# A change to a kernel

A Trainium2 kernel in raw Bass. Each change is traced through the code before it is run; then its result is given, and at the end why.

## The inputs

The reference program's inputs, by name, type and shape:

~~~text
x: float32 [16, 128, 128]
ctx_1024: float32 [16, 128, 128]
fside_BxSx4_0: float32 [16, 128, 4]
mask_Bx1x1xS2_ik0: int32 [16, 1, 1, 128]
g_xattn: float32 [2]
g_ffn: float32 [2]
L0_xattn_Wq: float32 [1024, 128]
L0_xattn_bq: float32 [1024]
L0_xattn_Wk: float32 [1024, 128]
L0_xattn_bk: float32 [1024]
L0_xattn_Wv: float32 [1024, 128]
L0_xattn_bv: float32 [1024]
L0_xattn_Wo: float32 [128, 1024]
L0_xattn_bo: float32 [128]
L0_xattn_Wg: float32 [16, 8]
L0_xattn_bg: float32 [16]
L0_ffn_router_prob: float32 [4, 256, 4]
L0_ffn_norm_w: float32 [128]
L0_ffn_norm_b: float32 [128]
L0_ffn_q_w: float32 [128, 128]
L0_ffn_q_b: float32 [128]
L0_ffn_k_w: float32 [128, 128]
L0_ffn_k_b: float32 [128]
L0_ffn_v_w: float32 [128, 128]
L0_ffn_v_b: float32 [128]
L0_ffn_o_w: float32 [128, 128]
L0_ffn_o_b: float32 [128]
L1_xattn_Wq: float32 [128, 128]
L1_xattn_bq: float32 [128]
L1_xattn_Wk: float32 [128, 128]
L1_xattn_bk: float32 [128]
L1_xattn_Wv: float32 [128, 128]
L1_xattn_bv: float32 [128]
L1_xattn_Wo: float32 [128, 128]
L1_xattn_bo: float32 [128]
L1_xattn_rel_emb: float32 [257, 16]
L1_ffn_router_w: float32 [8, 128]
L1_ffn_router_b: float32 [8]
L1_ffn_W: float32 [8, 128, 256]
L1_ffn_V: float32 [8, 128, 256]
L1_ffn_W_out: float32 [8, 256, 128]
~~~

## The kernel

This version passes the check below. Parts that the changes do not touch are left out, as marked.

~~~python
import math
from contextlib import ExitStack
import numpy as np
import concourse.bass as bass
from concourse import mybir
F32 = mybir.dt.float32
I32 = mybir.dt.int32
U32 = mybir.dt.uint32
ALU = mybir.AluOpType
ACT = mybir.ActivationFunctionType
AX = mybir.AxisListType
B, S, D = 16, 128, 128
NH, DK = 16, 64
# ... lines 14 to 26 left out
LAST = B - 1
def wait(eng, sem, value):
    if isinstance(value, int) and value <= 0:
        return
    eng.wait_ge(sem, value)
def over_batches(eng, body, tail=1):
    body(0, 0, 0, 0)
    body(1, 1, 1, 0)
    with eng.Fori(1, B // 2 - tail) as it:
        body(it * 2, 0, None, it)
        body(it * 2 + 1, 1, None, it)
    for b in range(B - 2 * tail, B):
        body(b, b % 2, b, b // 2)
class Stage:
    def __init__(self, sem, name, slots, width, nested):
        self.name = name
        self.NS = slots
        self.dh = width
        self.nested = nested
        self.s_S = sem(f"s_S_{name}")
        self.s_mx = sem(f"s_mx_{name}")
        self.s_exp = sem(f"s_exp_{name}")
        self.s_T = sem(f"s_T_{name}")
        self.s_Te = sem(f"s_Te_{name}")
        self.s_Of = sem(f"s_Of_{name}")
        self.s_Oe = sem(f"s_Oe_{name}")
        self.s_ot = sem(f"s_ot_{name}")
        self.s_ote = sem(f"s_ote_{name}")
        self.s_y = sem(f"s_y_{name}")
        self.s_ye = sem(f"s_ye_{name}")
# ... lines 57 to 62 stand in the diff
        self.s_mv = sem(f"s_mv_{name}")
        self.s_var = sem(f"s_var_{name}")
        self.s_rstd = sem(f"s_rstd_{name}")
        self.s_h = sem(f"s_h_{name}")
# ... lines 67 to 71 left out
        if nested:
# ... lines 73 to 75 left out
            self.s_var2 = sem(f"s_var2_{name}")
            self.s_rstd2 = sem(f"s_rstd2_{name}")
            self.s_xn = sem(f"s_xn_{name}")
# ... lines 79 to 92 stand in the diff
        def sb(name, shape, dt=F32):
            return ctx.enter_context(nc.sbuf_tensor(name, shape, dt))
        def sem(name):
            return ctx.enter_context(nc.semaphore(name))
        banks = {n: ctx.enter_context(nc.psum_tensor(n, [128, 512], F32))
                 for n in ("S0", "S1", "T0", "T1", "A0", "D0", "D1", "O0")}
        bS = [banks["S0"], banks["S1"]]
# ... lines 100 to 105 stand in the diff
        graw = sb("graw", [128, 4])
        mhalf = sb("mhalf", [128, 1])
        epst = sb("epst", [128, 1])
# ... lines 109 to 138 left out
        hS = [sb(f"hS{i}", [128, 128]) for i in range(2)]
        hTs = [sb(f"hTs{i}", [128, 128]) for i in range(2)]
        Pe = [sb(f"Pe{i}", [128, 4, 128]) for i in range(2)]
        PT = [sb(f"PT{i}", [128, 4, 128]) for i in range(2)]
# ... lines 143 to 155 left out
        s_S = sem("s_S"); s_mx = sem("s_mx"); s_exp = sem("s_exp"); s_P = sem("s_P")
        s_T = sem("s_T"); s_Te = sem("s_Te"); s_Of = sem("s_Of"); s_Oe = sem("s_Oe"); s_ot = sem("s_ot"); s_ote = sem("s_ote"); s_y = sem("s_y"); s_ye = sem("s_ye")
        s_qk = sem("s_qk"); s_qke = sem("s_qke"); s_ke = sem("s_ke"); s_G = sem("s_G"); s_Ge = sem("s_Ge")
        s_V = sem("s_V"); s_Ve = sem("s_Ve"); s_st = sem("s_st"); s_mv = sem("s_mv"); s_var = sem("s_var")
        s_rstd = sem("s_rstd"); s_h = sem("s_h"); s_ctx = [sem("s_ctx0"), sem("s_ctx1")]
# ... lines 161 to 164 left out
        NEST, REL = Stage(sem, "nest", 2, 16, True), Stage(sem, "rel", 4, 8, False)
# ... lines 166 to 169 left out
        for st in (NEST, REL):
# ... lines 171 to 177 left out
        BM = [unit(2 + i, [NH, 128]) for i in range(2)]
# ... lines 179 to 182 left out
        P4 = [kZ[1][:, 2 * i:2 * i + 2, :, :].rearrange("p a b k -> p (a b) k") for i in range(4)]
# ... lines 184 to 234 left out
        bAB = [(bS[0], bS[1]), (bT[0], bT[1])]
        bXT = [bA, bO]
        bY = [bG, bV]
        GD = 16 * 8
        block = ctx.enter_context(nc.Block())
        def vjob(b, i):
            return 2 + i if isinstance(b, int) and b < 0 else b * 5 + (6 + i)
        def xrow(n):
            return X[:, bass.ds(n, 1), :].rearrange("p a d -> p (a d)")
        def after(st, b, g, par, it):
            return (b, g + 1, par, it) if g < st.NS - 1 else (b + 1, 0, 1 - par, it + par)
        def small_pool(pool, st, before):
            def std(n, par, s_mv, s_var, s_rstd, mvt, r):
                pool.wait_ge(s_mv, n + 1)
                nc.gpsimd.tensor_tensor(r[:, par:par + 1], mvt[:, par, 1:2], epst[:], ALU.add).then_inc(s_var, 1)
                pool.wait_ge(s_var, n + 1)
                nc.gpsimd.tensor_tensor(r[:, par:par + 1], r[:, par:par + 1], mhalf[:], ALU.pow).then_inc(s_rstd, 1)
            def scale_norm(n, par):
                pool.wait_ge(st.s_xn, n + 1)
                nc.gpsimd.tensor_tensor(hS[par][:], hS[par][:], nw[:], ALU.mult).then_inc(st.s_xnw, 1)
                wait(pool, st.s_res, n * 2)
                nc.gpsimd.tensor_tensor(tmpx, h1[par], gates[:, 1:2].to_broadcast([128, 128]), ALU.mult).then_inc(st.s_xnw, 1)
                pool.wait_ge(st.s_xnw, n * 2 + 2)
                nc.gpsimd.tensor_tensor(hS[par][:], hS[par][:], nb[:], ALU.add).then_inc(st.s_h, 1)
                nc.gpsimd.tensor_tensor(tmpx, tmpx, gob, ALU.add).then_inc(st.s_res, 1)
                pool.wait_ge(st.s_res, n * 2 + 1)
                nc.gpsimd.tensor_tensor(xrow(n), xrow(n), tmpx, ALU.add).then_inc(st.s_res, 1)
            def keys(n, par):
                pool.wait_ge(st.s_qke, n + 1)
                wait(pool, st.s_S, (n - 1) * st.NS)
                heads = 4 * st.NS
# ... lines 266 to 272 stand in the diff
            pool.wait_ge(st.s_cst, 1)
            std1 = (st.s_mv, st.s_var, st.s_rstd, mv, rstd)
            if st.nested:
                std2 = (st.s_mv2, st.s_var2, st.s_rstd2, mv2, rstd2)
# ... lines 277 to 303 stand in the diff
                scale = D ** -0.5 if st.nested else st.dh ** -0.5
                nc.scalar.activation(q2[par], bA[:, 0:128], ACT.Identity, bias=st.bq[:], scale=scale)
                if not isinstance(n, int) or n >= 2:
                    act.wait_ge(st.s_kz, n - 1)
# ... lines 308 to 314 stand in the diff
                    at = st.at(g, par)
                    act.wait_ge(st.s_mx, u + 1)
                    if st.nested:
                        wait(act, st.s_T, u - 3)
                    wait(act, st.s_rs, u - 3)
                    for j in range(4):
                        src = bS[g % 2][:, 128 * j:128 * j + 128] if st.nested else P4[at][:, j, :]
# ... lines 322 to 330 stand in the diff
            dve.wait_ge(before, B)
            dve.wait_ge(st.s_w, 16 * (12 if st.nested else 11))
            link(V_.tensor_scalar(st.bq[:], st.bq[:], D ** -0.5 if st.nested else st.dh ** -0.5, None, ALU.mult))
            if st.nested:
# ... lines 335 to 343 left out
            def stats(n, par, src, six, out2, s_st, s_mv):
                V_.bn_stats(six[:, par, :], src).then_inc(s_st, 1)
# ... lines 346 to 348 left out
            def stats1(n, par):
                stats(n, par, xrow(n), st6, mv, st.s_st, st.s_mv)
            def norm1(n, par, dst, s_done):
                dve.wait_ge(st.s_rstd, n + 1)
                V_.tensor_scalar(dst, xrow(n), mv[:, par, 0:1], rstd[:, par:par + 1], ALU.subtract,
                                 ALU.mult).then_inc(s_done, 1)
            def inner_stats(n, par):
                if not isinstance(n, int) or n >= 2:
                    dve.wait_ge(st.s_res, (n - 1) * 2)
                norm1(n, par, h1[par], st.s_h1)
                dve.wait_ge(st.s_h1, n + 1)
                stats(n, par, h1[par], st62, mv2, st.s_st2, st.s_mv2)
# ... lines 361 to 367 stand in the diff
                dve.wait_ge(st.s_V, job + 1)
                V_.tensor_copy(hTs[par][:], bV[:, 0:128]).then_inc(st.s_Ve, 1)
            def evict_v(par, job):
                dve.wait_ge(st.s_V, job + 1)
                V_.tensor_tensor(V2[par], bV[:, 0:128], st.bv[:], ALU.add).then_inc(st.s_Ve, 1)
            def evict_o(b, g, par):
                while g < 0:
                    g += NS
                    b = b - 1
                    par = 1 - par
                at = st.at(g, par)
                dve.wait_ge(st.s_Of, b * NS + (g + 1))
                dve.wait_ge(st.s_rs, b * NS + (g + 1))
                w = 4 * st.dh
                V_.tensor_tensor(O2[:, w * g:w * g + w].rearrange("p (j d) -> p j d", j=4),
                                 bO[:, 0:w].rearrange("p (j d) -> p j d", j=4),
                                 rs[:, at, :].unsqueeze(2).to_broadcast([128, 4, st.dh]), ALU.mult).then_inc(st.s_Oe, 1)
            def evict_ot(n):
                dve.wait_ge(st.s_ot, n + 1)
                V_.tensor_copy(OT2, bY1[:, 0:128]).then_inc(st.s_ote, 1)
            def evict_y(n):
                dve.wait_ge(st.s_y, n + 1)
                if st.nested:
                    if not isinstance(n, int) or n >= 1:
# ... lines 392 to 395 left out
                    V_.tensor_tensor(xrow(n), xrow(n), tmpy, ALU.add).then_inc(st.s_x, 1)
                else:
                    V_.scalar_tensor_tensor(xrow(n), bY1[:, 0:128], gates[:, 2:3], xrow(n), ALU.mult,
                                            ALU.add).then_inc(st.s_ye, 1)
                    dve.wait_ge(st.s_ye, n + 1)
                    V_.tensor_tensor(xrow(n), xrow(n), st.bo[:], ALU.add).then_inc(st.s_x, 1)
            def invert(b, g, par):
                while g < 0:
# ... lines 404 to 406 left out
                at = st.at(g, par)
                dve.wait_ge(st.s_exp, b * NS + (g + 1))
                V_.reciprocal(rs[:, at, :], sums[:, at, :]).then_inc(st.s_rsr, 1)
                dve.wait_ge(st.s_rsr, b * NS + (g + 1))
                if st.nested:
                    reach = wide[:].rearrange("p (h d) -> p h d", d=st.dh)[:, 4 * g:4 * g + 4, 0]
                    V_.tensor_tensor(rs[:, at, :], rs[:, at, :], reach, ALU.mult).then_inc(st.s_rs, 1)
# ... lines 414 to 499 stand in the diff
                evict_o(B, -1, 0)
                evict_ot(LAST)
                evict_y(LAST)
            else:
                evict_o(B, -3, 0)
                evict_ot(B - 2)
                evict_o(B, -2, 0)
                evict_o(B, -1, 0)
                evict_y(B - 2)
                evict_ot(LAST)
                evict_y(LAST)
        def small_pe(pe, st, before):
# ... lines 512 to 514 left out
            def job_h(n, par, job):
                pe.wait_ge(st.s_h, n + 1)
                wait(pe, st.s_Ve, job)
                nc.tensor.transpose(bV[:, 0:128], hS[par][:], ident[:]).then_inc(st.s_V, 1)
            def source(par):
                return hTs[par] if st.nested else ctxS[par]
            def job_v(n, par, job):
                wait(pe, st.s_Ve, job)
                mm(bV[:, 0:128], source(par)[:], st.W[2][:]).then_inc(st.s_V, 1)
            def job_qk(n, par, hjob, half):
                pe.wait_ge(st.s_Ve, hjob + 1)
                if not st.nested:
                    pe.wait_ge(st.s_ctx[par], (half + 1) * 16)
                wait(pe, st.s_qke, n)
                mm(bA[:, 0:128], st.W[0][:], hTs[par][:])
                mm(bA[:, 128:256], st.W[1][:], source(par)[:]).then_inc(st.s_qk, 1)
            def job_s(b, g, par):
# ... lines 532 to 541 stand in the diff
                while g < 0:
                    g += NS
                    b = b - 1
# ... lines 545 to 553 stand in the diff
                    g += NS
                    b = b - 1
                    par = 1 - par
# ... lines 557 to 563 stand in the diff
                last.then_inc(st.s_Of, 1)
            def job_ot(n):
                pe.wait_ge(st.s_Oe, n * NS + NS)
                wait(pe, st.s_ye, n)
                nc.tensor.transpose(bY1[:, 0:128], O2, ident[:]).then_inc(st.s_ot, 1)
            def job_y(n):
                pe.wait_ge(st.s_ote, n + 1)
                mm(bY1[:, 0:128], OT2, st.W[3][:]).then_inc(st.s_y, 1)
            pe.wait_ge(before, B)
            pe.wait_ge(st.s_cst, 1)
# ... lines 574 to 606 stand in the diff
            job_pv(B, -2, 0)
            job_pv(B, -1, 0)
            if NS == 2:
                job_y(B - 2)
            job_ot(LAST)
            job_y(LAST)
# ... lines 613 to 629 left out
        def experts_pool(pool):
            pool.wait_ge(m_mv, 1)
            nc.gpsimd.tensor_scalar(rstd_all, mv_all[:, :, 1], EPS, None, ALU.add).then_inc(m_all, 1)
# ... lines 633 to 650 left out
        def experts_act(act):
            act.wait_ge(REL.s_x, B)
# ... lines 653 to 661 left out
        def evict_result(act, e):
            act.wait_ge(m_y, e + 1)
            wait(act, m_yd[e % 2], 16 * (e // 2))
            nc.scalar.copy(Ys[e % 2], bY[e % 2][:, 0:256]).then_inc(m_ye, 1)
        def experts_dve(dve, link):
            V_ = nc.vector
            dve.wait_ge(REL.s_x, B)
# ... lines 669 to 680 left out
            for n in range(B + 2):
# ... lines 682 to 687 left out
                if n >= 2:
                    dve.wait_ge(m_L, n - 1)
                    V_.tensor_tensor(logits[:, n - 2, :], bY[n % 2][:, 0:NE], rb, ALU.add).then_inc(m_Le, 1)
# ... lines 691 to 699 left out
            for k, one in enumerate((one0, one1)):
                link(V_.tensor_tensor(one, eid[:, k, :].unsqueeze(2).to_broadcast([128, B, NE]),
                                      iota8.unsqueeze(1).to_broadcast([128, B, NE]), ALU.is_equal))
            V_.tensor_tensor(cnt, one0, one1, ALU.add).then_inc(m_cnt, 1)
            V_.memset(base[:, 0, :], 0.0)
            dve.wait_ge(m_exp, 1)
            link(V_.tensor_scalar(weight[:, 0, :], gap, 1.0, None, ALU.add))
# ... lines 707 to 710 left out
            for n in range(1, B):
                link(V_.tensor_tensor(base[:, n, :], bS[1][:, NE * (n - 1):NE * n], base[:, n - 1, :], ALU.add))
            link(V_.tensor_tensor(pos, bS[0][:, 0:128].rearrange("p (n e) -> p n e", e=NE), base, ALU.add))
            for k, one in enumerate((one0, one1)):
                link(V_.tensor_tensor(picked, one, pos, ALU.mult))
                link(V_.tensor_reduce(place[:, k, :], picked, AX.X, ALU.add))
            link(V_.tensor_scalar(full, place, float(CAP), None, ALU.is_ge))
            link(V_.scalar_tensor_tensor(slot, eid, float(CAP), place, ALU.mult, ALU.add))
            link(V_.scalar_tensor_tensor(slot, full, float(16 * SLOTS), slot, ALU.mult, ALU.add))
            V_.tensor_copy(slot_u, slot).then_inc(m_slot, 1)
            link(V_.tensor_scalar(full, full, -1.0, 1.0, ALU.mult, ALU.add))
# ... lines 722 to 731 left out
            for n in range(B):
                dve.wait_ge(m_get[n // 4], 4 * 32)
                link(V_.scalar_tensor_tensor(X[:, n, :], Yg[:, 0, n, :], weight[:, 0, n:n + 1], X[:, n, :], ALU.mult, ALU.add))
                V_.scalar_tensor_tensor(X[:, n, :], Yg[:, 1, n, :], weight[:, 1, n:n + 1], X[:, n, :], ALU.mult,
                                        ALU.add).then_inc(m_x, 1)
        def experts_pe(pe):
            def mm(o, l, r, start=True, stop=True):
                return nc.tensor.matmul(o, l, r, start=start, stop=stop)
            pe.wait_ge(REL.s_x, B)
            pe.wait_ge(m_w, 16 * 7)
            for n in range(B + 1):
                if n < B:
                    pe.wait_ge(m_h, n + 1)
                    wait(pe, m_Te, n - 1)
                    nc.tensor.transpose(bXT[n % 2][:, 0:128], Hall[:, n, :], ident[:]).then_inc(m_T, 1)
# ... lines 747 to 752 left out
            mm(bS[0][:, 0:128], ustrict, both).then_inc(m_pre, 1)
            mm(bS[1][:, 0:128], ones, both).then_inc(m_pre, 1)
# ... lines 755 to 763 left out
            for e in range(NE):
                pe.wait_ge(m_xs[e], 16)
                wait(pe, m_xTe, e - 1)
                for t in range(2):
                    last = nc.tensor.transpose(bXT[e % 2][:, 128 * t:128 * t + 128], Xs[:, 2 * e + t, :], ident[:])
# ... lines 769 to 779 left out
        def _(sp):
            sp.dma_start(ident[:], A["ident"]).then_inc(s_ld, 16)
# ... lines 782 to 792 left out
            for st in (NEST, REL):
# ... lines 794 to 801 left out
            def load_ctx(n, par, known):
                if known is None or known >= 2:
                    wait(sp, s_V, vjob(n - 3, 3) + 1)
                sp.dma_start(ctxS[par][:], A["ctxT"][:, bass.ds(n, 1) if not isinstance(n, int) else slice(n, n + 1), :]
# ... lines 806 to 815 left out
            def body(b, par, known, it):
                spread(b, par, known)
                if known is None or known + 2 <= LAST:
                    load_ctx(b + 2, par, None if known is None else known + 2)
            over_batches(sp, body)
            sp.wait_ge(s_x1, B)
            sp.wait_ge(s_G, 4 * B)
            sp.dma_start(bias1, A["rel_bias"]).then_inc(REL.s_w, 16)
            sp.dma_start(mrow.bitcast(I32), A["mask"].partition_broadcast(128)).then_inc(REL.s_w, 16)
            if stop >= 4:
                for dst, name in ((We, "W_e"), (Ve, "V_e"), (Wout, "W_out"), (rwT, "rwT"), (ustrict, "ustrict")):
                    sp.dma_start(dst[:] if dst in (We, Ve, Wout) else dst, A[name]).then_inc(m_w, 16)
                for dst, name in ((rb, "rb"), (iota8, "iota8")):
# ... lines 829 to 835 stand in the diff
                             .rearrange("d a t -> d (a t)")).then_inc(REL.s_ctx[par], 16)
            if stop >= 3:
                rel_ctx(0, 0, 0)
                rel_ctx(1, 1, 1)
                def body(b, par, known, it):
                    if known is None or known + 2 <= LAST:
                        rel_ctx(b + 2, par, None if known is None else known + 2)
                over_batches(sp, body)
            if stop < 4:
                sp.wait_ge([None, s_x1, NEST.s_x, REL.s_x][stop], B)
# ... lines 846 to 850 left out
        def _(pool):
# ... lines 852 to 857 left out
            def prep(n, par):
                pool.wait_ge(s_mv, n + 1)
                nc.gpsimd.tensor_tensor(rstd[:, par:par + 1], mv[:, par, 1:2], epst[:], ALU.add).then_inc(s_var, 1)
# ... lines 861 to 864 left out
            def body(b, par, known, it):
                if known is None or known + 2 <= LAST:
                    prep(b + 2, par)
            over_batches(pool, body)
            if stop >= 2:
                small_pool(pool, NEST, s_x1)
            if stop >= 3:
                small_pool(pool, REL, NEST.s_x)
# ... lines 873 to 875 left out
        def _(act):
# ... lines 877 to 889 left out
            def evict_qk(b1, par, g):
                act.wait_ge(s_qk, b1 * 4 + (g + 1))
                for i in range(2):
                    t = 2 * g + i
                    last = nc.scalar.activation(qS[par][:, t, :], bA[:, 128 * i:128 * i + 128], ACT.Identity,
                                                bias=bq[:, t:t + 1], scale=DK ** -0.5)
                last.then_inc(s_qke, 1)
            def evict_g(b1, g):
                hg, half = g // 2, g % 2
                act.wait_ge(s_G, b1 * 4 + (g + 1))
                if not isinstance(b1, int) or b1 > 0:
                    wait(act, s_gd[hg], b1 * GD)
                nc.scalar.activation(Gc[hg][:, 4 * half:4 * half + 4, :].rearrange("p c m -> p (c m)"), bG[:, :],
                                     ACT.Identity, bias=bgp[:, hg:hg + 1]).then_inc(s_Ge, 1)
            act.wait_ge(s_wb, 1)
            for g in range(4):
                evict_g(0, g)
                evict_qk(0, 0, g)
            def body(b, par, known, it):
                for g in range(4):
                    u = b * 4 + g
                    act.wait_ge(s_mx, u + 1)
                    wait(act, s_T, u - 1)
                    for j in range(4):
                        last = nc.scalar.activation(Pe[g % 2][:, j, :], bS[g % 2][:, 128 * j:128 * j + 128], ACT.Exp,
                                                    bias=nmx[:, g % 2, j:j + 1])
                    last.then_inc(s_exp, 1)
                    if known != 0 or g > 0:
                        act.wait_ge(s_T, u)
                        wait(act, s_Of, u - 2)
                        nc.scalar.copy(PT[(g - 1) % 2][:].rearrange("p j q -> p (j q)"),
                                       bP[:, :]).then_inc(s_Te, 1)
                    if known is None or known < LAST:
                        evict_g(b + 1, g)
                        evict_qk(b + 1, 1 - par, g)
            over_batches(act, body)
            act.wait_ge(s_T, 4 * B)
            nc.scalar.copy(PT[1][:].rearrange("p j q -> p (j q)"), bP[:, :]).then_inc(s_Te, 1)
            if stop >= 2:
                small_act(act, NEST, s_x1)
            if stop >= 3:
                small_act(act, REL, NEST.s_x)
# ... lines 932 to 934 left out
        def _(dve):
# ... lines 936 to 948 left out
            link(V_.tensor_scalar(scl[:], scl[:], 1.0, None, ALU.add))
            link(V_.tensor_copy(valN[64:128], scl[64:128]))
            link(V_.tensor_tensor(valN[0:64], pn[0:64, 0], pn[0:64, 1], ALU.add))
# ... lines 952 to 955 left out
            link(V_.tensor_scalar(valM[64:128], valM[64:128], 1.0, None, ALU.add))
            link(V_.tensor_tensor(valM[0:64], rowM[0:64], valM[0:64], ALU.add))
# ... lines 958 to 972 left out
            with dve.Fori(0, B) as b:
# ... lines 974 to 976 left out
                V_.tensor_scalar(Kb, Eb, 100.0 / TWO_PI, phase[:, 0:1], ALU.mult, ALU.add).then_inc(s_redc, 1)
                dve.wait_ge(s_redc, b * 5 + 1)
                V_.tensor_scalar(Kb, Kb, ROUND, -ROUND, ALU.add, ALU.add).then_inc(s_redc, 1)
                V_.tensor_scalar(Eb, Eb, 100.0, None, ALU.mult).then_inc(s_redc, 1)
                dve.wait_ge(s_redc, b * 5 + 3)
                V_.scalar_tensor_tensor(Eb, Kb, -PI_HI, Eb, ALU.mult, ALU.add).then_inc(s_redc, 1)
                dve.wait_ge(s_redc, b * 5 + 4)
                V_.scalar_tensor_tensor(Eb, Kb, -PI_LO, Eb, ALU.mult, ALU.add).then_inc(s_redc, 1)
# ... lines 985 to 1002 left out
            def norm(n, par):
# ... lines 1004 to 1006 left out
                V_.tensor_scalar(hS[par][:], xb, mv[:, par, 0:1], rstd[:, par:par + 1], ALU.subtract,
                                 ALU.mult).then_inc(s_h, 1)
            def evict_h(par, job):
                dve.wait_ge(s_V, job + 1)
                V_.tensor_copy(hTs[par][:], bV[:, 0:128]).then_inc(s_Ve, 1)
            def evict_v(par, g, job):
                dve.wait_ge(s_V, job + 1)
                V_.tensor_tensor(Vs[par][:, 256 * g:256 * g + 256], bV[:, 0:256], bvb[:, 256 * g:256 * g + 256],
                                 ALU.add).then_inc(s_Ve, 1)
            def evict_k(b1, par, g):
                dve.wait_ge(s_qke, b1 * 4 + (g + 1))
                for r in range(2):
                    rows = slice(64 * r, 64 * r + 64)
                    last = V_.tensor_tensor(kZ[par][rows, 2 * g:2 * g + 2, r, :],
                                            bA[rows, 256:512].rearrange("p (i k) -> p i k", i=2),
                                            bk[rows, 2 * g:2 * g + 2].unsqueeze(2).to_broadcast([64, 2, 128]), ALU.add)
                last.then_inc(s_ke, 1)
            def evict_o(b, g):
                while g < 0:
                    g += 4
                    b = b - 1
                dve.wait_ge(s_Of, b * 4 + (g + 1))
                dve.wait_ge(s_rs, b * 4 + (g + 1))
                V_.tensor_tensor(Os[:, 4 * g:4 * g + 4, :], bO[:, 0:256].rearrange("p (j d) -> p j d", j=4),
                                 rs[:, g, :].unsqueeze(2).to_broadcast([128, 4, DK]), ALU.mult).then_inc(s_Oe, 1)
            def evict_ot(n, half):
                dve.wait_ge(s_ot, n * 2 + (half + 1))
                V_.tensor_copy(OTs[:, 4 * half:4 * half + 4, :].rearrange("p t q -> p (t q)"), bY1[:, :]).then_inc(s_ote, 1)
            def evict_y(n):
                dve.wait_ge(s_y, n + 1)
                V_.scalar_tensor_tensor(xrow(n), bY1[:, 0:128], gates[:, 0:1], xrow(n), ALU.mult, ALU.add).then_inc(s_ye, 1)
                dve.wait_ge(s_ye, n + 1)
                V_.tensor_tensor(xrow(n), xrow(n), bob[:], ALU.add).then_inc(s_x1, 1)
# ... lines 1040 to 1048 left out
            def top(b, g):
                u = b * 4 + g
                dve.wait_ge(s_S, u + 1)
                wait(dve, s_exp, u - 1)
                V_.tensor_reduce(nmx[:, g % 2, :], bS[g % 2][:, :].rearrange("p (j k) -> p j k", j=4), AX.X,
                                 ALU.max, negate=True).then_inc(s_mx, 1)
            top(0, 0)
            def body(b, par, known, it):
                for g in range(4):
                    u = b * 4 + g
                    first = known == 0
                    more = known is None or known < LAST
# ... lines 1061 to 1073 left out
                    dve.wait_ge(s_exp, u + 1)
# ... lines 1075 to 1107 left out
        def _(pe):
# ... lines 1109 to 1111 left out
            def job_h(n, par, job):
                pe.wait_ge(s_h, n + 1)
                wait(pe, s_Ve, job)
                nc.tensor.transpose(bV[:, 0:128], hS[par][:], ident[:]).then_inc(s_V, 1)
            def job_v(n, par, g, job, half):
                if g == 0:
                    pe.wait_ge(s_ctx[par], (half + 1) * 16)
                wait(pe, s_Ve, job)
                mm(bV[:, 0:256], ctxS[par][:], WvT[:, 256 * g:256 * g + 256]).then_inc(s_V, 1)
            def job_qk(n, par, g, hjob, half):
                if g == 0:
                    pe.wait_ge(s_Ve, hjob + 1)
                    pe.wait_ge(s_ctx[par], (half + 1) * 16)
                wait(pe, s_ke, n * 4 + g)
                for i in range(2):
                    t = 2 * g + i
                    mm(bA[:, 128 * i:128 * i + 128], WqT[:, 128 * t:128 * t + 128], hTs[par][:])
                for i in range(2):
                    t = 2 * g + i
                    last = mm(bA[:, 256 + 128 * i:384 + 128 * i], WkT[:, 128 * t:128 * t + 128], ctxS[par][:])
                last.then_inc(s_qk, 1)
# ... lines 1133 to 1139 left out
            def job_t(b, g):
                while g < 0:
                    g += 4
                    b = b - 1
                u = b * 4 + g
                pe.wait_ge(s_P, u + 1)
                wait(pe, s_Te, u)
                for j in range(4):
                    last = nc.tensor.transpose(bP[:, 128 * j:128 * j + 128], Pe[g % 2][:, j, :], ident[:])
                last.then_inc(s_T, 1)
            def job_pv(b, g, par):
# ... lines 1151 to 1154 left out
                pe.wait_ge(s_Te, b * 4 + (g + 1))
                wait(pe, s_Oe, b * 4 + g)
                if g == 0:
                    wait(pe, s_Ve, vjob(b - 1, 3) + 1)
# ... lines 1159 to 1161 left out
                last.then_inc(s_Of, 1)
            def job_ot(n, half):
                pe.wait_ge(s_Oe, n * 4 + 4)
                if half == 0:
                    wait(pe, s_ye, n)
                else:
                    pe.wait_ge(s_ote, n * 2 + 1)
                for i in range(4):
                    t = 4 * half + i
                    last = nc.tensor.transpose(bY1[:, 128 * i:128 * i + 128],
                                               Os[:, 2 * t:2 * t + 2, :].rearrange("p h d -> p (h d)"), ident[:])
                last.then_inc(s_ot, 1)
            def job_y(n):
                pe.wait_ge(s_ote, n * 2 + 2)
                for t in range(PAIRS):
                    last = mm(bY1[:, 0:128], OTs[:, t, :], WoT[:, t, :], start=t == 0, stop=t == PAIRS - 1)
                last.then_inc(s_y, 1)
            def job_s(b, g, par):
                u = b * 4 + g
                pe.wait_ge(s_ke, u + 1)
                wait(pe, s_exp, u - 1)
                for i in range(2):
                    t = 2 * g + i
                    last = mm(bS[g % 2][:, 256 * i:256 * i + 256], qS[par][:, t, :],
                              kZ[par][:, t, :, :].rearrange("p r k -> p (r k)"))
                last.then_inc(s_S, 1)
# ... lines 1188 to 1196 left out
            def body(b, par, known, it):
                first = known == 0
                more = known is None or known < LAST
# ... lines 1200 to 1240 left out
def layouts(I):
# ... lines 1242 to 1268 left out
    for n, w, src in (("nest", 16, "L0_ffn_{}_{}"), ("rel", 8, "L1_xattn_{}{}")):
# ... lines 1270 to 1281 left out
    at = np.clip(np.arange(S)[None, :] - np.arange(S)[:, None], -most, most) + most
# ... lines 1283 to 1302 left out
~~~

## The check

Each version is built for the chip and then run in the instruction-level simulator with its race detector on. The run must end, and the outputs must be finite and agree with the reference within bounds. A version can fail by a data race, a semaphore race, a deadlock, NaN or inf, wrong values, a read of memory that it has not written, or a refusal by the build. The simulator fills memory that was never written with NaN and refuses most reads of bytes that still belong to an earlier tile. The race detector takes semaphore waits and drains, with what follows from them, as order. Queue order serves between TensorE's matmuls and transposes, except in the row-tile case below; on another engine it does not order a compute instruction's write after an earlier compute instruction's read, whatever the distance. It also counts as data races, when nothing orders them, two engines on one PSUM bank and 32-partition quadrant, reads included; two matmuls from different row tiles of one tiling mode into one bank and quadrant; and two Pool instructions in which different Q7 cores both read or both write the same 16 partitions, the cores being counted from each operand's start partition. A wait on an engine's compute instruction covers its earlier compute instructions. Most reads of SBUF or PSUM bytes last written under another tensor's name are refused, padding included.

## Change 1, to the kernel above

~~~diff
--- before.py
+++ after.py
@@ -57,6 +57,7 @@
         self.s_qk = sem(f"s_qk_{name}")
         self.s_qke = sem(f"s_qke_{name}")
         self.s_kz = sem(f"s_kz_{name}")
+        self.s_add = sem(f"s_add_{name}")
         self.s_V = sem(f"s_V_{name}")
         self.s_Ve = sem(f"s_Ve_{name}")
         self.s_st = sem(f"s_st_{name}")
@@ -79,14 +80,14 @@
             self.s_xnw = sem(f"s_xnw_{name}")
             self.s_res = sem(f"s_res_{name}")
         else:
-            self.s_add = sem(f"s_add_{name}")
             self.s_bm = sem(f"s_bm_{name}")
             self.s_ctx = [sem(f"s_ctx{i}_{name}") for i in range(2)]
     def at(self, g, par):
         return g if self.NS == 4 else 2 * par + g
-    @staticmethod
-    def vjob(b, i):
-        return 2 + i if isinstance(b, int) and b < 0 else b * 2 + (3 + i)
+    def job_of_v(self, n):
+        return 2 if isinstance(n, int) and n == 0 else n * 2 + (2 if self.nested else 1)
+    def job_of_h(self, n):
+        return n if isinstance(n, int) and n < 2 else n * 2 + (-1 if self.nested else 0)
 def build_program(nc, A, out, stop=99):
     ctx = ExitStack()
     with ctx:
@@ -100,6 +101,7 @@
         bT = [banks["T0"], banks["T1"]]
         bP, bY1 = bT
         bA, bG, bV, bO = banks["A0"], banks["D0"], banks["D1"], banks["O0"]
+        bP2 = [bP, bG]
         X = sb("X", [128, B, D])
         ident = sb("ident", [128, 128])
         gates = sb("gates", [128, 4])
@@ -266,7 +268,7 @@
                 nc.gpsimd.tensor_tensor(st.KZ[par], k2[par].unsqueeze(1).to_broadcast([128, heads, 128]),
                                         st.hm[:].unsqueeze(2).to_broadcast([128, heads, 128]), ALU.mult).then_inc(st.s_kz, 1)
             def bias(n, par):
-                wait(pool, st.s_add, (n - 1) * st.NS)
+                wait(pool, st.s_S, (n - 1) * st.NS)
                 nc.gpsimd.tensor_tensor(BM[par], bias1, mneg[:, bass.ds(n, 1), :].to_broadcast([128, NH, 128]),
                                         ALU.add).then_inc(st.s_bm, 1)
             pool.wait_ge(before, B)
@@ -277,27 +279,32 @@
                 for n in range(3):
                     std(n, n % 2, *std1)
                     std(n, n % 2, *std2)
-                    if n < 2:
-                        scale_norm(n, n % 2)
+                    scale_norm(n, n % 2)
+                std(3, 1, *std1)
+                keys(0, 0)
+                keys(1, 1)
             else:
-                std(0, 0, *std1)
-                std(1, 1, *std1)
+                for n in range(3):
+                    std(n, n % 2, *std1)
                 bias(0, 0)
-            keys(0, 0)
+                keys(0, 0)
             def body(b, par, known, it):
-                if known is None or known < LAST:
-                    keys(b + 1, 1 - par)
-                    if not st.nested:
+                one, two, three, four = (known is None or known + n <= LAST for n in (1, 2, 3, 4))
+                if st.nested:
+                    if three:
+                        std(b + 3, 1 - par, *std2)
+                        scale_norm(b + 3, 1 - par)
+                    if four:
+                        std(b + 4, par, *std1)
+                    if two:
+                        keys(b + 2, par)
+                else:
+                    if one:
+                        keys(b + 1, 1 - par)
                         bias(b + 1, 1 - par)
-                if st.nested:
-                    if known is None or known + 2 <= LAST:
-                        scale_norm(b + 2, par)
-                    if known is None or known + 3 <= LAST:
+                    if three:
                         std(b + 3, 1 - par, *std1)
-                        std(b + 3, 1 - par, *std2)
-                elif known is None or known + 2 <= LAST:
-                    std(b + 2, par, *std1)
-            over_batches(pool, body, 2 if st.nested else 1)
+            over_batches(pool, body, 2)
         def small_act(act, st, before):
             def evict_qk(n, par):
                 act.wait_ge(st.s_qk, n + 1)
@@ -308,7 +315,17 @@
                 nc.scalar.activation(k2[par], bA[:, 128:256], ACT.Identity, bias=st.bk[:]).then_inc(st.s_qke, 1)
             act.wait_ge(before, B)
             act.wait_ge(st.s_cst, 1)
+            def evict_t(b, g):
+                while g < 0:
+                    g += st.NS
+                    b = b - 1
+                u = b * st.NS + g
+                act.wait_ge(st.s_T, u + 1)
+                wait(act, st.s_Of, u - 1)
+                nc.scalar.copy(PT[g % 2][:].rearrange("p j q -> p (j q)"), bP2[g % 2][:, :]).then_inc(st.s_Te, 1)
             evict_qk(0, 0)
+            if st.nested:
+                evict_qk(1, 1)
             def body(b, par, known, it):
                 for g in range(st.NS):
                     u = b * st.NS + g
@@ -322,9 +339,14 @@
                         last = nc.scalar.activation(P4[at][:, j, :], src, ACT.Exp, bias=nmx[:, g % 2, j:j + 1],
                                                     accum_out=sums[:, st.at(g, par), j:j + 1])
                     last.then_inc(st.s_exp, 1)
-                    if g == 0 and (known is None or known < LAST):
+                    if not (known == 0 and g == 0):
+                        evict_t(b, g - 1)
+                    if not st.nested and g == 0 and (known is None or known < LAST):
                         evict_qk(b + 1, 1 - par)
-            over_batches(act, body, 2 if st.nested else 1)
+                    if st.nested and g == 1 and (known is None or known + 2 <= LAST):
+                        evict_qk(b + 2, par)
+            over_batches(act, body, 2)
+            evict_t(B, -1)
         def small_dve(dve, st, before, link):
             V_ = nc.vector
             NS = st.NS
@@ -361,7 +383,7 @@
             def inner_norm(n, par):
                 dve.wait_ge(st.s_rstd2, n + 1)
                 if not isinstance(n, int) or n >= 2:
-                    dve.wait_ge(st.s_V, st.vjob(n - 4, 1) + 1 if not isinstance(n, int) or n > 3 else n - 1)
+                    dve.wait_ge(st.s_V, st.job_of_h(n - 2) + 1)
                 V_.tensor_scalar(hS[par][:], h1[par], mv2[:, par, 0:1], rstd2[:, par:par + 1], ALU.subtract,
                                  ALU.mult).then_inc(st.s_xn, 1)
             def evict_h(par, job):
@@ -414,86 +436,86 @@
                 else:
                     V_.tensor_tensor(rs[:, at, :], rs[:, at, :], valid[:, bass.ds(b, 1)].to_broadcast([128, 4]),
                                      ALU.mult).then_inc(st.s_rs, 1)
-            def evict_t(b, g):
-                while g < 0:
-                    g += NS
-                    b = b - 1
-                u = b * NS + g
-                dve.wait_ge(st.s_T, u + 1)
-                wait(dve, st.s_Of, u - 1)
-                V_.tensor_copy(PT[g % 2][:].rearrange("p j q -> p (j q)"), bP[:, :]).then_inc(st.s_Te, 1)
             if st.nested:
                 for n in range(3):
                     stats1(n, n % 2)
                     inner_stats(n, n % 2)
+                    inner_norm(n, n % 2)
                     if n < 2:
-                        inner_norm(n, n % 2)
+                        evict_h(n, n)
+                stats1(3, 1)
             else:
-                for n in range(2):
+                for n in range(3):
                     stats1(n, n % 2)
-                    norm1(n, n % 2, hS[n % 2][:], st.s_h)
-            evict_h(0, 0)
-            evict_h(1, 1)
+                    if n < 2:
+                        norm1(n, n % 2, hS[n % 2][:], st.s_h)
+                evict_h(0, 0)
+                evict_h(1, 1)
             evict_v(0, 2)
             def top(b, g, par):
                 u = b * NS + g
                 dve.wait_ge(st.s_S, u + 1)
-                if st.nested:
-                    src = bS[g % 2][:, :].rearrange("p (j k) -> p j k", j=4)
-                else:
+                src = bS[g % 2][:, :].rearrange("p (j k) -> p j k", j=4)
+                if not st.nested:
                     if g == 0:
                         dve.wait_ge(st.s_bm, b + 1)
                     wait(dve, st.s_T, u - 3)
+                    V_.tensor_tensor(P4[g][:], src, BM[par][:, 4 * g:4 * g + 4, :], ALU.add).then_inc(st.s_add, 1)
+                    dve.wait_ge(st.s_add, u + 1)
                     src = P4[g][:]
-                    V_.tensor_tensor(src, bS[g % 2][:, :].rearrange("p (j k) -> p j k", j=4),
-                                     BM[par][:, 4 * g:4 * g + 4, :], ALU.add).then_inc(st.s_add, 1)
-                    dve.wait_ge(st.s_add, u + 1)
                 wait(dve, st.s_exp, u - 1)
                 V_.tensor_reduce(nmx[:, g % 2, :], src, AX.X, ALU.max, negate=True).then_inc(st.s_mx, 1)
             top(0, 0, 0)
             def body(b, par, known, it):
                 first = known == 0
+                one, two, three, four = (known is None or known + n <= LAST for n in (1, 2, 3, 4))
+                if st.nested:
+                    if known not in (0, 1):
+                        evict_o(b, -3, par)
+                    top(b, 1, par)
+                    if not first:
+                        invert(b, -1, par)
+                    if known not in (0, 1):
+                        evict_ot(b - 2)
+                    if three:
+                        inner_stats(b + 3, 1 - par)
+                    if two:
+                        evict_h(par, st.job_of_h(b + 2))
+                    if one:
+                        top(b + 1, 0, 1 - par)
+                    if not first:
+                        evict_o(b, -2, par)
+                    invert(b, 0, par)
+                    if known not in (0, 1):
+                        evict_y(b - 2)
+                    if three:
+                        inner_norm(b + 3, 1 - par)
+                    if four:
+                        stats1(b + 4, par)
+                    if one:
+                        evict_v(1 - par, st.job_of_v(b + 1))
+                    return
                 for g in range(NS):
-                    if NS == 4 and g == 3 and not first:
+                    if g == 3 and not first:
                         evict_ot(b - 1)
-                    if NS == 2 and g == 0 and known not in (0, 1):
-                        evict_o(b, -3, par)
-                    if not (known == LAST and g == NS - 1):
+                    if one or g < 3:
                         top(*after(st, b, g, par, it)[:3])
-                    if NS == 4 and not (first and g < 3):
+                    if g == 2 and one:
+                        evict_v(1 - par, st.job_of_v(b + 1))
+                    if g == 3 and two:
+                        evict_h(par, st.job_of_h(b + 2))
+                    if not (first and g < 3):
                         evict_o(b, g - 3, par)
-                    if NS == 2 and g == 1 and not first:
-                        evict_o(b, -2, par)
                     if not (first and g == 0):
                         invert(b, g - 1, par)
-                        evict_t(b, g - 1)
-                    if NS == 2 and g == 0 and known not in (0, 1):
-                        evict_ot(b - 2)
-                    if g == 0:
-                        if st.nested:
-                            if known is None or known + 2 <= LAST:
-                                inner_norm(b + 2, par)
-                            if known is None or known + 3 <= LAST:
-                                stats1(b + 3, 1 - par)
-                        elif known is None or known + 2 <= LAST:
-                            stats1(b + 2, par)
-                    if g == 1:
-                        if st.nested:
-                            if known is None or known + 3 <= LAST:
-                                inner_stats(b + 3, 1 - par)
-                        elif known is None or known + 2 <= LAST:
-                            norm1(b + 2, par, hS[par][:], st.s_h)
-                        if known is None or known < LAST:
-                            evict_v(1 - par, st.vjob(b, 0))
-                    if NS == 4 and g == 3 and not first:
+                    if g == 0 and two:
+                        norm1(b + 2, par, hS[par][:], st.s_h)
+                    if g == 1 and three:
+                        stats1(b + 3, 1 - par)
+                    if g == 3 and not first:
                         evict_y(b - 1)
-                    if NS == 2 and g == 1 and known not in (0, 1):
-                        evict_y(b - 2)
-                if known is None or known + 2 <= LAST:
-                    evict_h(par, st.vjob(b, 1))
-            over_batches(dve, body, 2 if st.nested else 1)
+            over_batches(dve, body, 2)
             invert(B, -1, 0)
-            evict_t(B, -1)
             if NS == 4:
                 evict_o(B, -3, 0)
                 evict_o(B, -2, 0)
@@ -532,10 +554,7 @@
                 u = b * NS + g
                 if g == 0:
                     pe.wait_ge(st.s_kz, b + 1)
-                if st.nested:
-                    wait(pe, st.s_exp, u - 1)
-                else:
-                    wait(pe, st.s_add, u - 1)
+                wait(pe, st.s_exp if st.nested else st.s_add, u - 1)
                 mm(bS[g % 2][:, :], q2[par], st.KZ[par][:, 4 * g:4 * g + 4, :].rearrange("p h k -> p (h k)")
                    ).then_inc(st.s_S, 1)
             def job_t(b, g, par):
@@ -545,9 +564,9 @@
                     par = 1 - par
                 u = b * NS + g
                 pe.wait_ge(st.s_exp, u + 1)
-                wait(pe, st.s_Te, u)
+                wait(pe, st.s_Te, u - 1)
                 for j in range(4):
-                    last = nc.tensor.transpose(bP[:, 128 * j:128 * j + 128], P4[st.at(g, par)][:, j, :], ident[:])
+                    last = nc.tensor.transpose(bP2[g % 2][:, 128 * j:128 * j + 128], P4[st.at(g, par)][:, j, :], ident[:])
                 last.then_inc(st.s_T, 1)
             def job_pv(b, g, par):
                 while g < 0:
@@ -557,7 +576,7 @@
                 pe.wait_ge(st.s_Te, b * NS + (g + 1))
                 wait(pe, st.s_Oe, b * NS + g)
                 if g == 0:
-                    wait(pe, st.s_Ve, st.vjob(b - 1, 0) + 1)
+                    pe.wait_ge(st.s_Ve, st.job_of_v(b) + 1)
                 for j in range(4):
                     h = 4 * g + j
                     last = mm(bO[:, st.dh * j:st.dh * j + st.dh], PT[g % 2][:, j, :], V2[par][:, st.dh * h:st.dh * h + st.dh])
@@ -574,33 +593,53 @@
             job_h(0, 0, 0)
             job_h(1, 1, 1)
             job_qk(0, 0, 0, 0)
+            if st.nested:
+                job_qk(1, 1, 1, 0)
             job_v(0, 0, 2)
             job_s(0, 0, 0)
             def body(b, par, known, it):
                 first = known == 0
-                more = known is None or known < LAST
+                one, two = (known is None or known + n <= LAST for n in (1, 2))
+                if st.nested:
+                    job_s(b, 1, par)
+                    if not first:
+                        job_t(b, -1, par)
+                    if known not in (0, 1):
+                        job_ot(b - 2)
+                    if not first:
+                        job_pv(b, -2, par)
+                    if two:
+                        job_h(b + 2, par, st.job_of_h(b + 2))
+                    if one:
+                        job_s(b + 1, 0, 1 - par)
+                    job_t(b, 0, par)
+                    if known not in (0, 1):
+                        job_y(b - 2)
+                    if not first:
+                        job_pv(b, -1, par)
+                    if one:
+                        job_v(b + 1, 1 - par, st.job_of_v(b + 1))
+                    if two:
+                        job_qk(b + 2, par, st.job_of_h(b + 2), 0)
+                    return
                 for g in range(NS):
-                    if g == 0 and more:
-                        job_qk(b + 1, 1 - par, 1 if first else st.vjob(b - 1, 1), it + par)
-                    if not (known == LAST and g == NS - 1):
+                    if one or g < 3:
                         job_s(*after(st, b, g, par, it)[:3])
                     if not (first and g == 0):
                         job_t(b, g - 1, par)
-                    if NS == 2 and g == 0 and known not in (0, 1):
-                        job_ot(b - 2)
-                    if NS == 2 and g == 1 and known not in (0, 1):
-                        job_y(b - 2)
-                    if NS == 4 and g == 3 and not first:
+                    if g == 0 and one:
+                        job_qk(b + 1, 1 - par, 1 if first else st.job_of_h(b + 1), it + par)
+                    if g == 3 and not first:
                         job_y(b - 1)
                     if not (first and g < 2):
                         job_pv(b, g - 2, par)
-                    if NS == 4 and g == 2 and not first:
+                    if g == 2 and not first:
                         job_ot(b - 1)
-                    if g == 1 and more:
-                        job_v(b + 1, 1 - par, st.vjob(b, 0))
-                if known is None or known + 2 <= LAST:
-                    job_h(b + 2, par, st.vjob(b, 1))
-            over_batches(pe, body, 2 if st.nested else 1)
+                    if g == 1 and one:
+                        job_v(b + 1, 1 - par, st.job_of_v(b + 1))
+                    if g == 2 and two:
+                        job_h(b + 2, par, st.job_of_h(b + 2))
+            over_batches(pe, body, 2)
             job_t(B, -1, 0)
             if NS == 2:
                 job_ot(B - 2)
@@ -829,7 +868,7 @@
                     sp.dma_start(dst, A[name].partition_broadcast(128)).then_inc(m_w, 16)
             def rel_ctx(n, par, known):
                 if known is None or known >= 2:
-                    wait(sp, REL.s_V, REL.vjob(n - 3, 0) + 1)
+                    wait(sp, REL.s_V, REL.job_of_v(n - 2) + 1)
                 else:
                     sp.wait_ge(s_x1, B)
                 sp.dma_start(ctxS[par][:], A["ctxT"][:, bass.ds(n, 1) if not isinstance(n, int) else slice(n, n + 1), :]
~~~

### Trace

1. The hunks, in order.
   - `Stage`: `s_add` is now made for both stages. `vjob` is replaced by `job_of_v` and `job_of_h`, which number the jobs through `bV`.
   - `bP2 = [bP, bG]`: transposes alternate between banks T0 and D0.
   - Pool: `bias` waits on `s_S` instead of `s_add`. The prologue and body of `keys`, `std` and `scale_norm` are reordered, with tail 2.
   - ACT: gains `evict_t` (PSUM to `PT`, raises `s_Te`), and `evict_qk` runs two batches ahead in the nested stage.
   - DVE: `inner_norm` has a new `s_V` threshold, `evict_t` is gone, and the body is rewritten for the nested stage and for the other.
   - PE: `job_s` has its wait folded into one line, `job_t` waits `s_Te` at u - 1, `job_pv` waits for `job_of_v(b) + 1`, and the body is rewritten.
   - SP: `rel_ctx` uses `job_of_v(n - 2) + 1`.

2. Is `s_add` sound? It gains only an allocation in the nested stage. In the other stage the DVE still raises it once per `top` and waits `u + 1`. `bias(n)` waits `s_S >= (n-1)*4`. `BM[par]` was last read by the adds of batch n-2, whose last u is 4(n-1)-1. An S count of 4(n-1) needs `job_s` of that u, which waits `s_add >= u - 1`, so it covers adds only through u-2. The adds of u-1 and u are not covered by that wait alone. However, `keys(n)` runs just before `bias(n)` and waits `s_qke >= n + 1`. ACT reaches `evict_qk(n)` in body n-1 at g = 0, after `s_mx >= 4(n-1) + 1`, so the add of u = 4(n-1)-1 is done. That chain closes the question.

3. Transposes in two banks. `job_t` at u writes `bP2[g % 2]` after `s_Te >= u - 1`, so copy u-2 from the same bank has finished. `evict_t` writes `PT[g % 2]` after `s_Of >= u - 1`, so product u-2 has read it. D0 was last used in the main stage, and `pe.wait_ge(before, B)` stands ahead. ACT reading PSUM and writing SBUF is legal. Nothing here is open.

4. Nested buffers. `evict_qk(b+2)` overwrites `q2[par]` after ACT passed `s_mx >= 2b + 2`, hence after `job_s(b, 1)`. `keys(b+2)` waits `s_S >= 2(b+1)`, which covers both S jobs of batch b reading `KZ[par]`. `P4[at]` has four slots, and `s_T >= u - 3` releases u-4. `sums` is released by `s_rs >= u - 3`. `O2` is rewritten after `evict_ot(b-2)` has waited for its transpose. Each is closed by the wait named.

5. The nested prologue. DVE `inner_stats(2)` waits `s_res >= 2`. Pool performs `scale_norm(0)` first, which depends only on `inner_norm(0)`. DVE `inner_norm(2)` waits `s_V >= job_of_h(0) + 1 = 1`, and PE `job_h(0)` supplies it after `s_h >= 1`. The prologue moves on.

6. Does the numbering match the order in which `bV` is used? PE issues `job_h(0, 0, 0)`, `job_h(1, 1, 1)`, `job_v(0, 0, 2)`. In each nested body the order is `if two: job_h(b + 2, ...)`, then `if one: job_v(b + 1, ...)`.
   - b = 0: h(2) is job 3 and `job_of_h(2) = 2*2 - 1 = 3`. v(1) is job 4 and `job_of_v(1) = 1*2 + 2 = 4`. Both agree.
   - b = 1: h(3) is 5 and v(2) is 6. They agree.
   - b = 7: h(9) is 17 and v(8) is 18. They agree.
   - b = 13, with `known` 13: `two` is 15 <= 15, so h(15) is job 29. v(14) is job 30 and `job_of_v(14) = 30`. They agree.
   - b = 14, with `known` 14: `two` is 16 <= 15, false, so no h is issued. v(15) is therefore the next job, number 31. `job_of_v(15) = 15*2 + 2 = 32`.

7. Is the difference harmless? `job_v` says `wait(pe, s_Ve, job)`, so PE waits `s_Ve >= 32` before v(15). `s_Ve` rises once per `evict_h` or `evict_v`, and 31 jobs (0 to 30) precede, so it can stand at 31. The 32nd rise can come only from DVE `evict_v(1 - par, st.job_of_v(b + 1))`, which waits `s_V >= 33`. `s_V` also stands at 31 and would rise only through the very job PE is holding. In total there are 16 h jobs and 16 v jobs, so 33 is never reached even if PE passed.

8. Could something else add the missing count? The printed nested users of `s_V` and `s_Ve` are `job_h`, `job_v`, `evict_h` and `evict_v` alone. The old `vjob(b, 0) = 2b + 3` was applied with v before h, so b = 14 gave 31, which matches the passing version. Moving h ahead of v made the closed form skip a number when h stops. The last trip is in the unrolled tail (`over_batches(..., 2)` unrolls 12 to 15), so n is the integer 15. `job_of_v` has a special case for n = 0 but none for 15.

9. The other stage. There PE issues v(b+1) at g = 1 and h(b+2) at g = 2: v(1) is 3 and `2*1 + 1 = 3`; h(2) is 4 and `2*2 = 4`; v(15) is 31 and `15*2 + 1 = 31`. The `rel_ctx` waits use this correct numbering. `job_pv` in the nested stage would want `32 + 1 = 33` for batch 15, a second wait that cannot be met.

10. Weighing. The accesses followed in steps 2 to 5 are ordered by the waits named. The count in step 7 is certain on every schedule: in the nested stage, PE stops before v(15), and DVE stops on `s_V >= 33`. The outer stage then waits for `NEST.s_x` to reach B, which cannot come. The forecast is a hang in the last batches of the nested stage.

Verdict before the run: it deadlocks (chance of passing: 3 in 100).

### Result

The version deadlocked.

~~~text
DeadlockException: Deadlock detected!
simulate(): machine quiescent with 14 timeline(s) still parked — deadlock:
  Core 0: PE waits for DVE, DVE waits for PE.
  The program has branches, so an instruction said to be still to come may never run.
  Core 0: PE is stuck at I-5548 (Matmult, kernel.py:536): s_Ve_nest (Sem166) is 31 and must be >= 32. DVE I-3238 (TensorTensor, kernel.py:394) would add 1, but DVE is stuck at it.
  Core 0: DVE is stuck at I-3238 (TensorTensor, kernel.py:394): s_V_nest (Sem165) is 31 and must be >= 33. PE I-5548 (Matmult, kernel.py:536) would add 1, but PE is stuck at it.
  Core 0: SP is stuck at I-280 (DMACopy, kernel.py:874): s_V_rel (Sem200) is 0 and must be >= 3. PE I-5613 (Matmult, kernel.py:540) would add 1, but comes 47 instructions after I-5548, where PE is stuck; 15 more instructions would add to it.
  Core 0: PL is stuck at I-627 (EventSemaphore, just before kernel.py:251): s_x_nest (Sem174) is 13 and must be >= 16. DVE I-3263 (TensorTensor, kernel.py:418) would add 1, but comes 15 instructions after I-3238, where DVE is stuck; 2 more instructions would add to it.
  Core 0: ACT is stuck at I-1597 (EventSemaphore, just before kernel.py:325): s_T_nest (Sem153) is 29 and must be >= 30. PE I-5556 (Matmult, kernel.py:569) would add 1, but comes 6 instructions after I-5548, where PE is stuck; 2 more instructions would add 
~~~

## Trying a fix

Step 6 found it, and step 7 the stall. PE at 31 of 32 on `s_Ve_nest` is `job_v` for batch 15; DVE at 31 of 33 on `s_V_nest` is its `evict_v`. The printed message is cut within its ACT line. `job_of_v(LAST)` must be 31.

~~~diff
--- before.py
+++ after.py
@@ -86,5 +86,7 @@
         return g if self.NS == 4 else 2 * par + g
     def job_of_v(self, n):
-        return 2 if isinstance(n, int) and n == 0 else n * 2 + (2 if self.nested else 1)
+        if isinstance(n, int) and n in (0, LAST):
+            return 2 if n == 0 else 2 * B - 1
+        return n * 2 + (2 if self.nested else 1)
     def job_of_h(self, n):
         return n if isinstance(n, int) and n < 2 else n * 2 + (-1 if self.nested else 0)
~~~

PE then asks for 31, which jobs 0 to 30 supply; `evict_v` asks for 32, which v(15) supplies, and `job_pv` for batch 15 asks for 32, the full total. In the REL stage the value was already 31 and stays so. Batch 15 is a plain integer wherever `job_of_v` is asked for it. The risk is a race or stall in the rewritten REL body, which the hang hid; its printed waits trace through, so passing is likely. Chance of passing: 83 in 100.

The patched version passed the check.

The passing run confirms that the patch cures the count: v(15) is job 31 for PE, `evict_v` and `job_pv`. It also shows that the hang hid no second fault in the REL stage, in the orders in which it ran. It was not run on a chip. Nothing is given up: no wait is added beyond the program's order and no part of the change is undone.

## Why change 1 failed

The rule is that a wait must not ask for more than the count already reached plus the increments that can still arrive without passing that wait; it comes from the code and the message. Before the change v stood ahead of h in each body, so in body 14 the h that drops out would have come after v(15), the last job, and the form never had to skip. A chip would hang too: the Trainium skill's page on debugging hangs names unsatisfiable semaphore waits as a cause.

The trace in hindsight. The forecast was right, by the real cause. Steps 6 and 7 decided it. Recounted, step 8's old `vjob(14, 0)` is 14*2 + 3 = 31, as said. Step 9's 33 for `job_pv` of batch 15 is also right. One sentence of step 8 is false as written: `job_h`, `job_v`, `evict_h` and `evict_v` are the only printed nested instructions that raise `s_V` or `s_Ve`, but not the only users, since `inner_norm` waits on `s_V` and `job_qk` and `job_pv` wait on `s_Ve`. Those waits add no count, so the step's conclusion stands. The nested prologue and bodies up to 13 ran, and body 14 ran to the reported point. The patched version's pass settles the remaining order questions of steps 2 to 5 for the checker, for the orders in which it ran. Step 4 leaned partly on left-out lines, such as the storage of `sums`.

To carry over. When a reordering changes the closed form that numbers the jobs, recount the first and last batches and every place where a job drops out under a condition, and compare each semaphore wait with the count so far plus the increments that can still arrive without passing it.
